# A change to a kernel

A Trainium2 kernel in Tile. Each change is traced through the code before it is run; then its result is given, and at the end why.

## The inputs

The reference program's inputs, by name, type and shape:

~~~text
L0_attn_u: float32 [2, 1024, 128]
L0_attn_W_in: float32 [772, 128]
L0_attn_conv_w: float32 [512, 4]
L0_attn_conv_b: float32 [512]
L0_attn_dt_bias: float32 [4]
L0_attn_A_log: float32 [4]
L0_attn_D: float32 [4]
L0_attn_norm_weight: float32 [256]
L0_attn_W_out: float32 [128, 256]
L0_ffn_w1: float32 [8, 128, 64]
L0_ffn_b1: float32 [8, 64]
L0_ffn_w2: float32 [8, 64, 128]
L0_ffn_b2: float32 [8, 128]
L0_ffn_centroids: float32 [8, 128]
L0_ffn_w_route: float32 [8, 128]
L1_attn_Wq: float32 [128, 128]
L1_attn_Wk: float32 [128, 128]
L1_attn_Wv: float32 [128, 128]
L1_attn_Wb: float32 [128]
L1_attn_ln_g: float32 [128]
L1_attn_ln_b: float32 [128]
L1_ffn_router_w: float32 [8, 128]
L1_ffn_experts_bias: float32 [8]
L1_ffn_w1: float32 [8, 128, 256]
L1_ffn_w3: float32 [8, 128, 256]
L1_ffn_w2: float32 [8, 256, 128]
L1_ffn_sw1: float32 [1, 128, 256]
L1_ffn_sw3: float32 [1, 128, 256]
L1_ffn_sw2: float32 [1, 256, 128]
L2_attn_ln_g: float32 [128]
L2_attn_ln_b: float32 [128]
L2_attn_w_qkv: float32 [128, 384]
L2_attn_b_qkv: float32 [384]
L2_attn_w_gate: float32 [128, 128]
L2_attn_b_gate: float32 [128]
L2_attn_w_proj: float32 [128, 128]
L2_attn_b_proj: float32 [128]
L2_ffn_norm1_w: float32 [128]
L2_ffn_Wq: float32 [128, 128]
L2_ffn_Wk: float32 [128, 32]
L2_ffn_Wv: float32 [128, 32]
L2_ffn_Wo: float32 [128, 128]
L2_ffn_norm2_w: float32 [128]
L2_ffn_router_w: float32 [128, 8]
L2_ffn_router_b: float32 [8]
L2_ffn_W1: float32 [8, 128, 512]
L2_ffn_b1: float32 [8, 512]
L2_ffn_W2: float32 [8, 128, 512]
L2_ffn_b2: float32 [8, 512]
L2_ffn_W3: float32 [8, 512, 128]
L2_ffn_b3: float32 [8, 128]
L3_attn_norm_w: float32 [128]
L3_attn_op_w: float32 [128, 128]
L3_attn_op_b: float32 [128]
L3_attn_f_in_w: float32 [514, 64]
L3_attn_f_conv_w: float32 [384, 4]
L3_attn_f_conv_b: float32 [384]
L3_attn_f_dt_bias: float32 [2]
L3_attn_f_A_log: float32 [2]
L3_attn_f_D: float32 [2]
L3_attn_f_gnorm_w: float32 [128]
L3_attn_f_outp_w: float32 [64, 128]
L3_attn_b_in_w: float32 [514, 64]
L3_attn_b_conv_w: float32 [384, 4]
L3_attn_b_conv_b: float32 [384]
L3_attn_b_dt_bias: float32 [2]
L3_attn_b_A_log: float32 [2]
L3_attn_b_D: float32 [2]
L3_attn_b_gnorm_w: float32 [128]
L3_attn_b_outp_w: float32 [64, 128]
L3_ffn_router_w: float32 [16, 128]
L3_ffn_router_bias: float32 [16]
L3_ffn_up_proj: float32 [16, 128, 64]
L3_ffn_gate_proj: float32 [16, 128, 64]
L3_ffn_down_proj: float32 [16, 64, 128]
L3_ffn_sh_gate: float32 [128, 128]
L3_ffn_sh_up: float32 [128, 128]
L3_ffn_sh_down: float32 [128, 128]
~~~

## The kernel

This version passes the check below. Parts that the changes do not touch are left out, as marked.

~~~python
from contextlib import ExitStack
import numpy as np
import concourse.bacc as bacc
import concourse.bass as bass
import concourse.tile as tile
from concourse import mybir
from concourse.bass_utils import run_bass_kernel_spmd
F32 = mybir.dt.float32
F32R = mybir.dt.float32r
AF = mybir.ActivationFunctionType
ALU = mybir.AluOpType
AX = mybir.AxisListType
PSUM = bass.MemoryType.PSUM
P = 128
NB, SEQ = 2, 1024
T = NB * SEQ
NT = T // P
TPB = SEQ // P
G = 4
NG = NT // G
BIG = 1e30
class Pack:
    def __init__(self):
        self.parts, self.at, self.n = [], {}, 0
    def add(self, name, a):
        a = np.asarray(a)
        rows, dims = a.shape[0], a.shape[1:]
        flat = np.zeros((P, int(np.prod(dims))), np.float32)
        flat[:rows] = a.reshape(rows, -1)
        self.at[name] = (rows, self.n, dims)
        self.parts.append(flat)
        self.n += flat.shape[1]
    def array(self):
        return np.ascontiguousarray(np.concatenate(self.parts, axis=1))
class View:
    def __init__(self, t, pack):
        self.t, self.at = t, pack.at
    def __getitem__(self, name):
        rows, off, dims = self.at[name]
        n = int(np.prod(dims))
        ap = self.t[:rows, off : off + n]
        if len(dims) == 2:
            ap = ap.rearrange("p (a b) -> p a b", b=dims[1])
        elif len(dims) == 3:
            ap = ap.rearrange("p (a b c) -> p a b c", b=dims[1], c=dims[2])
        return ap
def rows_to_all(v):
    v = np.asarray(v).reshape(-1)
    return np.broadcast_to(v, (P, v.shape[0]))
def per_channel(v, blocks):
    v = np.asarray(v)
    v = v.reshape((blocks, P) + v.shape[1:])
    return np.moveaxis(v, 0, 1)
# ... lines 54 to 69 left out
        same = row // (2 * b) == col // (2 * b)
# ... lines 71 to 79 left out
    half = P // 2
# ... lines 81 to 104 left out
def pack_l1(i):
    k = Pack()
    k.add("wq", i["L1_attn_Wq"])
    k.add("wkvb", np.concatenate([np.asarray(i["L1_attn_Wk"]), np.asarray(i["L1_attn_Wv"]), np.asarray(i["L1_attn_Wb"])[:, None]], 1))
    k.add("g", rows_to_all(i["L1_attn_ln_g"]))
    k.add("b", rows_to_all(i["L1_attn_ln_b"]))
    k.add("wr", np.asarray(i["L1_ffn_router_w"]).T)
    k.add("br", rows_to_all(i["L1_ffn_experts_bias"]))
    return k
# ... lines 114 to 157 left out
class Kern:
    def __init__(self, tc, c):
        self.tc, self.nc, self.c = tc, tc.nc, c
        self.turn = 0
    def copy(self, out, in_):
        self.turn += 1
        if self.turn % 2:
            self.nc.scalar.copy(out, in_)
        else:
            self.nc.vector.tensor_copy(out, in_)
    def mm(self, out, lhsT, rhs, start=True, stop=True):
        self.nc.tensor.matmul(out, lhsT=lhsT, rhs=rhs, start=start, stop=stop)
    def to_feature_major(self, ps, src, dst, g):
        pt = ps.tile([P, G, P], F32, name="tp", tag="ps")
        for j in range(G):
            self.nc.tensor.transpose(pt[:, j, :], src(g * G + j), self.c["ident"])
        self.copy(dst[:, g * G * P : (g + 1) * G * P], pt.rearrange("p a b -> p (a b)"))
    def rsqrt(self, out, in_, mul, eps):
        nc = self.nc
        nc.vector.tensor_scalar(out, in_, mul, eps, ALU.mult, ALU.add)
        nc.scalar.activation(out, out, AF.Sqrt)
        nc.vector.reciprocal(out, out)
    def moments(self, pool, src, n, eps, tag):
        nc = self.nc
        mv = pool.tile([P, n, 2], F32, name=tag + "mv", tag=tag + "mv")
        rs = pool.tile([P, n], F32, name=tag + "rs", tag=tag + "rs")
        for j in range(n):
            st = pool.tile([P, 6], F32, name=tag + "st", tag=tag + "st", bufs=4)
            nc.vector.bn_stats(st, src(j))
            nc.vector.bn_aggr(mv[:, j, :], st)
        self.rsqrt(rs, mv[:, :, 1], 1.0, eps)
        return mv, rs
    def normalise(self, pool, ps, x, xn, xT):
        for g in range(NG):
            mv, rs = self.moments(pool, lambda j: x[:, g * G + j, :], G, 1e-5, "ln")
            for j in range(G):
                i = g * G + j
                self.nc.vector.tensor_scalar(xn[:, i, :], x[:, i, :], mv[:, j, 0:1], rs[:, j : j + 1], ALU.subtract, ALU.mult)
            self.to_feature_major(ps, lambda i: xn[:, i, :], xT, g)
    def sumsq(self, pool, out, in_):
        junk = pool.tile([P, in_.free_size()], F32, name="junk", tag="junk", bufs=2)
        self.nc.scalar.activation(junk, in_, AF.Square, accum_out=out)
    def softplus(self, pool, out, x, shape):
        nc = self.nc
        t = lambda n: pool.tile(shape, F32, name="sp" + n, tag="sp" + n)
# ... lines 203 to 215 left out
    def top2(self, pool, lg, E):
# ... lines 217 to 220 left out
        for n in range(2):
            t = lambda s, w: pool.tile(w, F32, name=f"r{s}{n}", tag=f"r{s}{n}")
# ... lines 223 to 229 left out
            if n == 0:
                rest = pool.tile(big, F32, name="rrest", tag="rrest")
# ... lines 232 to 234 left out
    def top2_weights(self, pool, lg, E):
# ... lines 236 to 238 left out
        d = pool.tile([P, NT], F32, name="rd", tag="rd")
        w = pool.tile([P, NT], F32, name="rw", tag="rw")
        comb = pool.tile(big, F32, name="comb", tag="comb")
# ... lines 242 to 250 left out
    def logits(self, pool, ps, xT, w, bias, E):
        pl = ps.tile([P, NT, E], F32, name="plg", tag="ps")
        for i in range(NT):
            self.mm(pl[:, i, :], xT[:, i * P : (i + 1) * P], w)
        lg = pool.tile([P, NT, E], F32, name="lg", tag="lg")
        self.nc.vector.tensor_add(lg, pl, bias.unsqueeze(1).to_broadcast([P, NT, E]))
        return lg
    def expert_bias(self, pool, ps, comb, bias, acc, add):
        E = 8
        for g in range(NG):
            pt = ps.tile([P, G, P], F32, name="pct", tag="ps")
            for j in range(G):
                self.mm(pt[:E, j, :], comb[:, g * G + j, :], self.c["ident"])
            ct = pool.tile([E, G, P], F32, name="combT", tag="combT", bufs=2)
            self.copy(ct, pt[:E])
            pb = ps.tile([P, G, P], F32, name="pcb", tag="ps")
# ... lines 267 to 273 left out
    def add_scaled(self, acc, i, out, w):
        self.nc.vector.scalar_tensor_tensor(acc[:, i, :], out, w, acc[:, i, :], ALU.mult, ALU.add)
    def mamba(self, pool, ps, m):
        nc, c = self.nc, self.c
        H, back, xT, d = m["H"], m["back"], m["xT"], m["tag"]
        CX = 64 * H
        nx = CX // P
        nblk = nx + 2
        upto, after = (c["ge"], c["lt"]) if back else (c["le"], c["gt"])
        NH = NT * H
        sz = pool.tile([P, NT, CX], F32, name=d + "sz", tag=d + "sz")
        dtr = pool.tile([P, NT, H], F32, name=d + "dtr", tag=d + "dtr")
        for i in range(NT):
            pz = ps.tile([P, CX + H], F32, name="pz", tag="ps")
# ... lines 288 to 290 left out
        small = lambda n: pool.tile([P, NT, H], F32, name=d + n, tag=d + n)
        dt, dA = small("dt"), small("dA")
        self.softplus(pool, dt, dtr, [P, NT, H])
        na = pool.tile([P, H], F32, name=d + "na", tag=d + "na")
# ... lines 295 to 297 left out
        pc = ps.tile([P, 3, NH], F32, name="pc", tag="ps")
# ... lines 299 to 301 left out
        cA = pool.tile([P, NT, H], F32, name=d + "cA", tag=d + "cA")
        ex = pool.tile([P, 3, NT, H], F32, name=d + "ex", tag=d + "ex")
# ... lines 304 to 306 left out
        yd = pool.tile([P, NT, H], F32, name=d + "rv", tag=d + "rv")
        nc.vector.tensor_mul(yd, ex[:, 1], dt)
        for b in range(NB):
            xr = pool.tile([P, nblk, SEQ + 3], F32, name="xr", tag="xr")
            xs = pool.tile([P, nblk, SEQ], F32, name="xs", tag="xs")
# ... lines 312 to 314 left out
            for k in range(nblk):
                for h in range(SEQ // 512):
                    px = ps.tile([P, 512], F32, name="px", tag="ps")
# ... lines 318 to 326 left out
            for n, t in enumerate(order):
# ... lines 328 to 332 left out
                pt = ps.tile([P, nx + 1, P], F32, name="pt", tag="ps")
                for k in range(nx + 1):
                    nc.tensor.transpose(pt[:, k, :], xs[:, k, now], c["ident"])
                px = pt[:, :nx, :].rearrange("p a b -> p (a b)").rearrange("p (h q) -> p h q", q=64)
                xdt = pool.tile(wide, F32, name="xdt", tag="xdt", bufs=2)
                nc.vector.tensor_mul(xdt, px, col(dt))
                y = pool.tile(wide, F32, name="y", tag="y", bufs=2)
                nc.vector.tensor_mul(y, px, m["D"].unsqueeze(2).to_broadcast(wide))
                pcb = ps.tile([P, P], F32, name="pcb", tag="ps")
                self.mm(pcb, Bf, Cf)
                cb = pool.tile([P, P], F32, name="cbm", tag="cbm", bufs=2)
                nc.vector.tensor_mul(cb, pcb, upto)
                lay = [P, H, P]
                da = pool.tile(lay, F32, name="da", tag="da", bufs=2)
                nc.gpsimd.tensor_mul(da, upto.unsqueeze(1).to_broadcast(lay), dA[:, i, :].unsqueeze(2).to_broadcast(lay))
                pd = ps.tile(lay, F32, name="pd", tag="ps")
                self.mm(pd.rearrange("p a b -> p (a b)"), c["ones"], da.rearrange("p a b -> p (a b)"))
                M = pool.tile(lay, F32, name="M", tag="M", bufs=2)
# ... lines 351 to 354 left out
                py = ps.tile([P, 2, CX], F32, name="py", tag="ps")
# ... lines 356 to 358 left out
                if state is not None:
                    self.mm(py[:, 1, :], Cf, state.rearrange("p h q -> p (h q)"))
                    yi = pool.tile(wide, F32, name="yi", tag="yi", bufs=2)
                    nc.vector.tensor_mul(yi, py[:, 1, :].rearrange("p (h q) -> p h q", q=64), col(eA))
                    nc.gpsimd.tensor_add(y, y, yi)
                if n < TPB - 1:
                    Bt = pool.tile([P, P], F32, name="Bt", tag="Bt", bufs=2)
                    nc.scalar.copy(Bt, pt[:, nx, :])
                    xst = pool.tile(wide, F32, name="xst", tag="xst", bufs=2)
                    nc.vector.tensor_mul(xst, px, col(yd))
                    pst = ps.tile([P, CX], F32, name="pst", tag="ps")
                    self.mm(pst, Bt, xst.rearrange("p h q -> p (h q)"))
                    p3 = pst.rearrange("p (h q) -> p h q", q=64)
                    new = pool.tile(wide, F32, name="state", tag="state", bufs=3)
# ... lines 373 to 381 left out
    def project_out(self, pool, ps, i, y, nx, w, out):
        nc = self.nc
        pt = ps.tile([P, nx, P], F32, name="pyt", tag="ps")
        for k in range(nx):
            nc.tensor.transpose(pt[:, k, :], y[:, k * P : (k + 1) * P], self.c["ident"])
        yT = pool.tile([P, nx, P], F32, name="yT", tag="yT", bufs=2)
        self.copy(yT, pt)
        po = ps.tile([P, P], F32, name="pyo", tag="ps")
        for k in range(nx):
            self.mm(po, yT[:, k, :], w[:, k, :], k == 0, k == nx - 1)
        self.copy(out, po)
def grp(a, g):
    return a[:, g * G : (g + 1) * G, :]
def layer0(K, x, xn, xT, w):
    nc, tc, c = K.nc, K.tc, K.c
    with ExitStack() as es:
        pa = es.enter_context(tc.tile_pool(name="a0", bufs=1))
        pf = es.enter_context(tc.tile_pool(name="f0", bufs=1))
        sa = es.enter_context(tc.tile_pool(name="sa0", bufs=5, space=PSUM))
        sf = es.enter_context(tc.tile_pool(name="sf0", bufs=3, space=PSUM))
        K.normalise(pf, sf, x, xn, xT)
        s = pa.tile([P, NT, P], F32, name="s")
        ssq = pa.tile([P, NT], F32, name="ssq")
        wo = pa.tile([P, 2, P], F32, name="wo")
        for k in range(2):
            nc.vector.tensor_scalar_mul(wo[:, k, :], w["wo"][:, k, :], w["nw"][:, k : k + 1])
        def out(i, y):
            K.sumsq(pa, ssq[:, i : i + 1], y)
            K.project_out(pa, sa, i, y, 2, wo, s[:, i, :])
        K.mamba(pa, sa, dict(H=4, back=False, xT=xT, tag="m", wz=w["wz"], wx=w["wx"], cw=w["cw"], cb=w["cb"], dt_bias=w["dt_bias"], A_log=w["A_log"], D=w["D"], out=out))
        K.rsqrt(ssq, ssq, 1.0 / 256, 1e-5)
        cs = pf.tile([8, 1], F32, name="cs")
        cn = pf.tile([8, P], F32, name="cn")
# ... lines 415 to 419 left out
        pcn = sf.tile([P, 8], F32, name="pcn", tag="ps")
        K.mm(pcn, cn, c["ident"][:8, :8])
        wr = pf.tile([P, 16], F32, name="wr")
        nc.vector.tensor_copy(wr[:, :8], pcn)
        nc.vector.tensor_copy(wr[:, 8:], w["wr"])
        rn = pf.tile([P, NT], F32, name="rn")
# ... lines 426 to 430 left out
        pl = sf.tile([P, NT, 16], F32, name="pl", tag="ps")
# ... lines 432 to 434 left out
        lg = pf.tile(big, F32, name="lg")
        nc.vector.tensor_mul(lg, pl[:, :, :8], rn.unsqueeze(2).to_broadcast(big))
        nc.vector.tensor_add(lg, lg, pl[:, :, 8:])
        (m1, _), (m2, _) = K.top2(pf, lg, 8)
        keep = pf.tile(big, F32, name="keep")
        gates = pf.tile(big, F32, name="gates")
# ... lines 441 to 444 left out
        gs = pf.tile([P, NT], F32, name="gs")
# ... lines 446 to 448 left out
        acc = pf.tile([P, NT, P], F32, name="acc")
        K.expert_bias(pf, sf, gates, w["b2"], acc, None)
        for g in range(NG):
            hT = pf.tile([P, 4, 512], F32, name="hT", bufs=2)
            for k in range(4):
                ph = sf.tile([P, 512], F32, name="ph", tag="ps")
                K.mm(ph, w["w1"][:, k * P : (k + 1) * P], xT[:, g * 512 : (g + 1) * 512])
                nc.scalar.activation(hT[:, k, :], ph, AF.Gelu, bias=w["b1"][:, k : k + 1])
            for j in range(G):
                i = g * G + j
                po = [sf.tile([P, 4, P], F32, name="po", tag="ps") for _ in range(2)]
# ... lines 460 to 471 left out
def layer1(K, x, xn, xT, w, inp):
    nc, tc, c = K.nc, K.tc, K.c
    four = [P, G, P]
    with ExitStack() as es:
        pa = es.enter_context(tc.tile_pool(name="a1", bufs=1))
        pg = es.enter_context(tc.tile_pool(name="g1", bufs=1))
        pf = es.enter_context(tc.tile_pool(name="f1", bufs=1))
        sa = es.enter_context(tc.tile_pool(name="sa1", bufs=4, space=PSUM))
        sf = es.enter_context(tc.tile_pool(name="sf1", bufs=4, space=PSUM))
        K.normalise(pf, sf, x, xn, xT)
        big = lambda n: pa.tile([P, NT, P], F32, name=n)
        kn, qT, WT, TV, AT, o = big("kn"), big("qT"), big("WT"), big("TV"), big("AT"), big("o")
        for g in range(NG):
            tmp = lambda n, bufs=1: pg.tile(four, F32, name=n, tag=n, bufs=bufs)
            flat = lambda a: a.rearrange("p a b -> p (a b)")
            kr, vb, kb = tmp("kr"), tmp("vb"), tmp("kb")
            beta = pg.tile([P, G], F32, name="beta", bufs=2)
            kk = pg.tile([P, G], F32, name="kk", bufs=2)
            for j in range(G):
                i = g * G + j
                pk = sa.tile([P, 257], F32, name="pk", tag="ps")
# ... lines 493 to 506 left out
            pq = sa.tile([P, 512], F32, name="pq", tag="ps")
# ... lines 508 to 510 left out
            for src, dst in ((kg, kT), (kb, kbT)):
                pt = sa.tile(four, F32, name="pkt", tag="ps")
                for j in range(G):
                    nc.tensor.transpose(pt[:, j, :], src[:, j, :], c["ident"])
                K.copy(dst, pt)
            LT = tmp("LT")
            pl = sa.tile(four, F32, name="pLT", tag="ps")
# ... lines 518 to 520 left out
            pl = sa.tile(four, F32, name="pAT", tag="ps")
# ... lines 522 to 525 left out
            for lv in range(7):
# ... lines 527 to 529 left out
                if lv == 0:
                    nc.vector.tensor_sub(TTn, c["ident"].unsqueeze(1).to_broadcast(four), Lm)
                    pt = sa.tile(four, F32, name="pT0", tag="ps")
                    for j in range(G):
                        nc.tensor.transpose(pt[:, j, :], TTn[:, j, :], c["ident"])
                    Tm = tmp("T", 2)
                    K.copy(Tm, pt)
                    TT = TTn
                    continue
                pu = sa.tile(four, F32, name="pU", tag="ps")
                for j in range(G):
                    K.mm(pu[:, j, :], Lm[:, j, :], Tm[:, j, :])
                U = tmp("U", 2)
                K.copy(U, pu)
                pt = sa.tile(four, F32, name="pTT", tag="ps")
# ... lines 545 to 547 left out
                if lv < 6:
                    pt = sa.tile(four, F32, name="pT", tag="ps")
# ... lines 550 to 554 left out
                TT = TTn
            pt = sa.tile(four, F32, name="pW", tag="ps")
# ... lines 557 to 559 left out
            pt = sa.tile(four, F32, name="pTV", tag="ps")
# ... lines 561 to 563 left out
        S = [None] * NB
        for t in range(TPB):
            for b in range(NB):
                i = b * TPB + t
                po = sa.tile([P, P], F32, name="pO", tag="ps")
                if t == 0:
                    u = TV[:, i, :]
                else:
                    pw = sa.tile([P, P], F32, name="pWS", tag="ps")
                    K.mm(pw, WT[:, i, :], S[b])
                    u = pg.tile([P, P], F32, name="u", tag="u", bufs=4)
# ... lines 575 to 578 left out
                if t < TPB - 1:
                    psn = sa.tile([P, P], F32, name="pS", tag="ps")
                    K.mm(psn, kn[:, i, :], u)
                    Sn = pg.tile([P, P], F32, name="S", tag="S", bufs=4)
# ... lines 583 to 595 left out
        acc = pf.tile([P, NT, P], F32, name="acc")
        for e in range(-1, 8):
            w1, w3, w2 = (inp[n][e] if e >= 0 else inp["s" + n][0] for n in ("w1", "w3", "w2"))
            t13 = pf.tile([P, 2, 256], F32, name="t13", bufs=3)
            t2 = pf.tile([P, 2, P], F32, name="t2", bufs=3)
# ... lines 601 to 603 left out
            for g in range(NG):
                rhs = xT[:, g * 512 : (g + 1) * 512]
                hT = pf.tile([P, 2, 512], F32, name="hT", bufs=2)
                for k in range(2):
                    pgt = sf.tile([P, 512], F32, name="pgt", tag="ps")
                    put = sf.tile([P, 512], F32, name="put", tag="ps")
                    K.mm(pgt, t13[:, 0, k * P : (k + 1) * P], rhs)
                    K.mm(put, t13[:, 1, k * P : (k + 1) * P], rhs)
                    sg = pf.tile([P, 512], F32, name="sg", bufs=2)
                    nc.scalar.activation(sg, pgt, AF.Silu)
                    nc.vector.tensor_mul(hT[:, k, :], sg, put)
                po = sf.tile(four, F32, name="po", tag="ps")
# ... lines 616 to 627 left out
def layer2(K, x, xn, xT, w, inp):
    nc, tc, c = K.nc, K.tc, K.c
    four = [P, G, P]
    flat = lambda a: a.rearrange("p a b -> p (a b)")
    with ExitStack() as es:
        keep = es.enter_context(tc.tile_pool(name="k2", bufs=1))
        s = keep.tile([P, NT, P], F32, name="s")
        h = keep.tile([P, NT, P], F32, name="h")
        with ExitStack() as e1:
            pa = e1.enter_context(tc.tile_pool(name="a2", bufs=1))
            pf = e1.enter_context(tc.tile_pool(name="f2", bufs=1))
            sm = e1.enter_context(tc.tile_pool(name="sm2", bufs=2, space=PSUM))
            sf = e1.enter_context(tc.tile_pool(name="sf2", bufs=3, space=PSUM))
            so = e1.enter_context(tc.tile_pool(name="so2", bufs=1, space=PSUM))
            K.normalise(pf, sf, x, xn, xT)
            linear_attention(K, pa, sf, xn, xT, w, s)
            softmax_attention(K, pf, sf, sm, so, xn, w, h)
        with ExitStack() as e2:
            pf = e2.enter_context(tc.tile_pool(name="m2", bufs=1))
            sf = e2.enter_context(tc.tile_pool(name="sm2", bufs=8, space=PSUM))
            hT = pf.tile([P, T], F32, name="hnT")
            rs = pf.tile([P, NT], F32, name="rs")
            for g in range(NG):
# ... lines 651 to 653 left out
                hn = pf.tile(four, F32, name="hn", bufs=2)
# ... lines 655 to 659 left out
            acc = pf.tile([P, NT, P], F32, name="acc")
            K.expert_bias(pf, sf, comb, w["b3"], acc, h)
            for e in range(8):
                t1 = pf.tile([P, 512], F32, name="t1", bufs=3)
                t2 = pf.tile([P, 512], F32, name="t2", bufs=3)
                t3 = pf.tile([P, 4, P], F32, name="t3", bufs=3)
# ... lines 666 to 668 left out
                for g in range(NG):
                    rhs = hT[:, g * 512 : (g + 1) * 512]
                    hh = pf.tile([P, 4, 512], F32, name="hh", bufs=2)
                    for k in range(4):
                        at = slice(e * 4 + k, e * 4 + k + 1)
                        p1 = sf.tile([P, 512], F32, name="p1", tag="ps")
                        p2 = sf.tile([P, 512], F32, name="p2", tag="ps")
                        K.mm(p1, t1[:, k * P : (k + 1) * P], rhs)
                        K.mm(p2, t2[:, k * P : (k + 1) * P], rhs)
                        sg = pf.tile([P, 512], F32, name="sg", bufs=3)
                        nc.scalar.activation(sg, p1, AF.Silu, bias=w["b1"][:, at])
                        nc.vector.scalar_tensor_tensor(hh[:, k, :], p2, w["b2"][:, at], sg, ALU.add, ALU.mult)
                    po = sf.tile(four, F32, name="po", tag="ps")
# ... lines 682 to 690 left out
def linear_attention(K, pa, sa, xn, xT, w, s):
    nc, c = K.nc, K.c
    four = [P, G, P]
    run = None
    for g in range(NG):
        two = lambda n, shape, bufs=1: pa.tile(shape, F32, name=n, tag=n, bufs=bufs)
# ... lines 697 to 702 left out
        pt = sa.tile(four, F32, name="pxl", tag="ps")
        for j in range(G):
            nc.tensor.transpose(pt[:, j, :], xl[:, j, :], c["ident"])
# ... lines 706 to 709 left out
        for j in range(G):
            i = g * G + j
            pq = sa.tile([P, 512], F32, name="pqg", tag="ps")
# ... lines 713 to 724 left out
        ao = two("ao", four)
        for j in range(G):
# ... lines 727 to 731 left out
            kv = pa.tile([P, 1152], F32, name="kv", tag="kv", bufs=3)
# ... lines 733 to 735 left out
            prod = pa.tile([P, 144, 8], F32, name="prod", tag="prod", bufs=2)
            for a, b in ((0, 512), (512, 1024), (1024, 1152)):
                pc = sa.tile([P, 512], F32, name="pcum", tag="ps")[:, : b - a]
# ... lines 739 to 748 left out
            elif i % TPB < TPB - 1:
                new = pa.tile([P, 1152], F32, name="run", tag="run", bufs=2)
                nc.gpsimd.tensor_add(new, run, kv)
                run = new
            nd = pa.tile([P, 144], F32, name="nd", tag="nd", bufs=2)
# ... lines 754 to 757 left out
        pt = sa.tile(four, F32, name="pao", tag="ps")
        for j in range(G):
            nc.tensor.transpose(pt[:, j, :], ao[:, j, :], c["ident"])
        aT = two("aT", four)
        K.copy(aT, pt)
        pp = sa.tile(four, F32, name="pproj", tag="ps")
# ... lines 764 to 766 left out
def softmax_attention(K, pf, sf, sm, so, xn, w, h):
    nc, c = K.nc, K.c
    four = [P, G, P]
    scale = float(np.float32(1.0) / np.sqrt(np.float32(8.0)))
    ident = pf.tile([P, P], F32R, name="identR")
    nc.vector.tensor_copy(ident, c["ident"])
    ones = pf.tile([P, P], F32R, name="onesR")
    nc.vector.tensor_copy(ones, c["ones"])
    nge = pf.tile([P, P], F32R, name="ngeR")
    nc.vector.tensor_copy(nge, c["nge"])
    nle = pf.tile(four, F32R, name="nleR")
    nc.vector.tensor_copy(nle, c["nle"].unsqueeze(1).to_broadcast(four))
    mp = [pf.tile(four, F32R, name=f"mp{n}") for n in range(2)]
    for t in mp:
        nc.vector.memset(t.bitcast(F32), 0.0)
    def parts(dst, src, low):
        high = pf.tile([P, 512], F32R, name="high", tag="high", bufs=2)
        nc.scalar.copy(high, src)
        nc.vector.scalar_tensor_tensor(dst, high.bitcast(F32), low, src, ALU.mult, ALU.add)
    def scores(qT, kT, sb):
        now = slice(sb * P, (sb + 1) * P)
        W = (sb + 1) * P
        chunks = [(a, min(512, W - a)) for a in range(0, W, 512)]
        mx = pf.tile([P, len(chunks), 4, 4], F32, name=f"mx{len(chunks)}", bufs=2)
        for j in range(4):
            for n, (a, m) in enumerate(chunks):
                for half in range(2):
                    pm = sm.tile([P, 2, 512], F32, name="pm", tag="pm")
                    for r in range(2):
                        g = 2 * half + r
                        rows = slice(32 * g, 32 * g + 32)
                        K.mm(pm[:, r, :m], qT[rows, j, now], kT[rows, a : a + m], True, a + m < W)
                    if a + m == W:
                        for r in range(2):
                            K.mm(pm[:, r, m - P : m], ident, nge, False, True)
                    nc.vector.tensor_reduce(mx[:, n, j, 2 * half : 2 * half + 2], pm[:, :, :m], AX.X, ALU.max)
        top = mx[:, 0]
        if len(chunks) > 1:
            top = pf.tile([P, 4, 4], F32, name="top", bufs=2)
            nc.vector.tensor_max(top, mx[:, 0], mx[:, 1])
        m = mp[sb % 2].rearrange("p j (g r) -> p j g r", r=32)
        nc.vector.tensor_scalar_mul(m[:, :, :, 0], top, -1.0)
        nc.vector.scalar_tensor_tensor(m[:, :, :, 1], top, -1.0, m[:, :, :, 0].bitcast(F32), ALU.mult, ALU.subtract)
        pt = sf.tile(four, F32, name="pmt", tag="ps")
        for j in range(4):
            K.mm(pt[:, j, :], mp[sb % 2][:, j, :], ident)
        mT = pf.tile(four, F32R, name="mT", bufs=2)
        nc.scalar.copy(mT, pt)
        return mT
    for b in range(NB):
        xrT = pf.tile([P, SEQ], F32, name="xrT")
        rs = pf.tile([P, TPB], F32, name="ars")
        for g in range(TPB // G):
# ... lines 820 to 824 left out
            xw = pf.tile(four, F32, name="xw", bufs=2)
# ... lines 826 to 831 left out
            xr = pf.tile(four, F32, name="xr", bufs=2)
            t2 = pf.tile([P, G, 64], F32, name="t2", bufs=2)
            t3 = pf.tile([P, G, 64], F32, name="t3", bufs=2)
# ... lines 835 to 840 left out
            K.to_feature_major(sf, lambda i: xr[:, i % G, :], xrT, g)
        qT = pf.tile([P, 4, SEQ], F32R, name="qT")
        kT = pf.tile([P, SEQ], F32R, name="kT")
        va = pf.tile([P, TPB, 4, 32], F32, name="va")
        nc.gpsimd.memset(va, 0.0)
        nc.gpsimd.memset(va[:, :, :, 8], 1.0)
        for g in range(TPB // G):
            cols = slice(g * 512, (g + 1) * 512)
            pk = sf.tile([P, 512], F32, name="pk", tag="ps")
            K.mm(pk, w["wk"], xrT[:, cols])
            parts(kT[:, cols], pk, c["klow"])
            for j in range(4):
                pq = sf.tile([P, 512], F32, name="pq", tag="ps")
                K.mm(pq, w["wq"][:, j, :], xrT[:, cols])
                parts(qT[:, j, cols], pq, c["qlow"])
            pv = sf.tile([P, G, 32], F32, name="pv", tag="ps")
# ... lines 857 to 860 left out
        for sb in range(TPB):
            i = b * TPB + sb
            now = slice(sb * P, (sb + 1) * P)
            mT = scores(qT, kT, sb)
            po = so.tile([P, 4, P], F32, name="pat", tag="pat")
            behind = None
            for tb in range(sb + 2):
                ahead = []
                for g in range(4) if tb <= sb else ():
                    rows, two = slice(32 * g, 32 * g + 32), slice(32 * g, 32 * g + 2)
                    psc = sf.tile(four, F32, name="psc", tag="ps")
                    K.mm(psc, kT[rows, tb * P : (tb + 1) * P], qT[rows, :, now], True, False)
                    K.mm(psc, ones[two, :], mT[two, :, :], False, tb < sb)
                    if tb == sb:
                        K.mm(psc, ident, nle, False, True)
                    pr = pf.tile(four, F32, name="pr", bufs=6)
                    nc.scalar.activation(pr, psc, AF.Exp, scale=scale)
                    ahead.append(pr)
                for g, pr in enumerate(behind or ()):
                    K.mm(po[32 * g : 32 * g + 32], va[:, tb - 1, g, :], pr, tb == 1, tb == sb + 1)
                behind = ahead
            ao = pf.tile(four, F32, name="ao", bufs=2)
            nc.scalar.copy(ao, po)
            pt = sf.tile(four, F32, name="pat2", tag="ps")
            for j in range(4):
                nc.tensor.transpose(pt[:, j, :], ao[:, j, :], c["ident"])
            hv = pt.rearrange("p j (g r) -> p g j r", r=32)
            rec = pf.tile([P, 4, 4], F32, name="rec", bufs=2)
            nc.vector.reciprocal(rec, hv[:, :, :, 8])
            at = pf.tile([P, P], F32, name="at", bufs=2)
            nc.vector.tensor_mul(at.rearrange("p (g j d) -> p g j d", j=4, d=8), hv[:, :, :, :8], rec.unsqueeze(3).to_broadcast([P, 4, 4, 8]))
            pt = sf.tile([P, P], F32, name="patT", tag="ps")
            nc.tensor.transpose(pt, at, c["ident"])
            aT = pf.tile([P, P], F32, name="aT", bufs=2)
            nc.scalar.copy(aT, pt)
            ph = sf.tile([P, P], F32, name="pho", tag="ps")
            K.mm(ph, aT, w["wo"])
            nc.vector.tensor_add(h[:, i, :], ph, xn[:, i, :])
def layer3(K, x, xn, xT, w, inp, out):
    nc, tc, c = K.nc, K.tc, K.c
    four = [P, G, P]
    with ExitStack() as es:
        pa = es.enter_context(tc.tile_pool(name="a3", bufs=1))
        pf = es.enter_context(tc.tile_pool(name="f3", bufs=1))
        sa = es.enter_context(tc.tile_pool(name="sa3", bufs=4, space=PSUM))
        sf = es.enter_context(tc.tile_pool(name="sf3", bufs=4, space=PSUM))
        gate = pf.tile([P, 9, P], F32, name="gate")
        up = pf.tile([P, 9, P], F32, name="up")
        down = pf.tile([P, 9, P], F32, name="down")
# ... lines 910 to 915 left out
        xrT = pa.tile([P, T], F32, name="xrT")
        rs = pa.tile([P, NT], F32, name="ars")
        for g in range(NG):
# ... lines 919 to 922 left out
            xw = pa.tile(four, F32, name="xw")
# ... lines 924 to 928 left out
        for n, d in enumerate("fb"):
            rows = slice(64 * n, 64 * n + 64)
            pw = sa.tile([P, P], F32, name="pwo", tag="ps")
            K.mm(pw, w["outp"][rows, :], w["opT"][rows, :])
            wo = pa.tile([P, 1, P], F32, name=d + "wo")
            nc.vector.tensor_scalar_mul(wo[:, 0, :], pw, w[d + "nw"])
            s = pa.tile([P, NT, P], F32, name=d + "s")
            ssq = pa.tile([P, NT], F32, name=d + "ssq")
            def done(i, y, s=s, ssq=ssq, wo=wo):
                K.sumsq(pa, ssq[:, i : i + 1], y)
                K.project_out(pa, sa, i, y, 1, wo, s[:, i, :])
# ... lines 940 to 949 left out
        acc = pf.tile([P, NT, P], F32, name="acc")
        for g in range(NG):
            rhs = xT[:, g * 512 : (g + 1) * 512]
            hT = pf.tile([P, 9, 512], F32, name="hT")
            for k in range(9):
                pgt = sf.tile([P, 512], F32, name="pgt", tag="ps")
                put = sf.tile([P, 512], F32, name="put", tag="ps")
                K.mm(pgt, gate[:, k, :], rhs)
                K.mm(put, up[:, k, :], rhs)
                sg = pf.tile([P, 512], F32, name="sg", bufs=2)
                nc.scalar.activation(sg, pgt, AF.Silu)
                nc.vector.tensor_mul(hT[:, k, :], sg, put)
            po = sf.tile(four, F32, name="psh", tag="ps")
# ... lines 963 to 965 left out
            for j in range(G):
                i = g * G + j
                for k0 in (0, 4):
                    po = [sf.tile([P, 4, P], F32, name="po", tag="ps") for _ in range(2)]
# ... lines 970 to 982 left out
def build(tc, io, packs):
    nc = tc.nc
    with ExitStack() as ctx:
        pool = ctx.enter_context(tc.tile_pool(name="const", bufs=1))
        x = pool.tile([P, NT, P], F32, name="x")
        src = io["x"].rearrange("b (t p) d -> p (b t) d", p=P)
        for g in range(NG):
            nc.sync.dma_start(grp(x, g), src[:, g * G : (g + 1) * G, :])
        xn = pool.tile([P, NT, P], F32, name="xn")
        xT = pool.tile([P, T], F32, name="xT")
        def load(into, n):
            t = into.tile([P, packs[n].n], F32, name="w_" + n)
            nc.scalar.dma_start(t, io[n])
            return View(t, packs[n])
        K = Kern(tc, load(pool, "c"))
        with tc.tile_pool(name="const0", bufs=1) as pool0:
# ... lines 999 to 1004 left out
def kernel(**inputs):
# ... lines 1006 to 1013 left out
    io = {n: nc.dram_tensor(f"in_{n}", a.shape, F32, kind="ExternalInput").ap() for n, a in arrays.items()}
    io["out"] = nc.dram_tensor("out", (NB, SEQ, P), F32, kind="ExternalOutput").ap()
# ... lines 1016 to 1020 left out
~~~

## The check

Each version is built for the chip and then run in the instruction-level simulator with its race detector on. The run must end, and the outputs must be finite and agree with the reference within bounds. A version can fail by a data race, a semaphore race, a deadlock, NaN or inf, wrong values, a read of memory that it has not written, or a refusal by the build. The simulator fills memory that was never written with NaN and refuses most reads of bytes that still belong to an earlier tile. Tile gives a tile its slot at its first write; tiles of one tag take their slots in the order in which the code first writes them, while other ready work may be reordered; a deadlock over slots is found when the kernel is built.

## Change 1, to the kernel above

~~~diff
--- before.py
+++ after.py
@@ -634,17 +634,19 @@
         s = keep.tile([P, NT, P], F32, name="s")
         h = keep.tile([P, NT, P], F32, name="h")
         with ExitStack() as e1:
-            pa = e1.enter_context(tc.tile_pool(name="a2", bufs=1))
             pf = e1.enter_context(tc.tile_pool(name="f2", bufs=1))
             sm = e1.enter_context(tc.tile_pool(name="sm2", bufs=2, space=PSUM))
-            sf = e1.enter_context(tc.tile_pool(name="sf2", bufs=3, space=PSUM))
+            sc = e1.enter_context(tc.tile_pool(name="sc2", bufs=3, space=PSUM))
             so = e1.enter_context(tc.tile_pool(name="so2", bufs=1, space=PSUM))
-            K.normalise(pf, sf, x, xn, xT)
-            linear_attention(K, pa, sf, xn, xT, w, s)
-            softmax_attention(K, pf, sf, sm, so, xn, w, h)
+            K.normalise(pf, sc, x, xn, xT)
+            with tc.manual_schedule(engines={mybir.EngineType.PE}):
+                softmax_attention(K, pf, sm, sc, so, xn, w, h)
         with ExitStack() as e2:
+            pa = e2.enter_context(tc.tile_pool(name="a2", bufs=1))
             pf = e2.enter_context(tc.tile_pool(name="m2", bufs=1))
-            sf = e2.enter_context(tc.tile_pool(name="sm2", bufs=8, space=PSUM))
+            sa = e2.enter_context(tc.tile_pool(name="sa2", bufs=3, space=PSUM))
+            sf = e2.enter_context(tc.tile_pool(name="sf2", bufs=5, space=PSUM))
+            linear_attention(K, pa, sa, xn, xT, w, s)
             hT = pf.tile([P, T], F32, name="hnT")
             rs = pf.tile([P, NT], F32, name="rs")
             for g in range(NG):
@@ -764,56 +766,19 @@
         for j in range(G):
             K.mm(pp[:, j, :], aT[:, j, :], w["wp"])
         nc.vector.tensor_add(grp(s, g), pp, w["bp"].unsqueeze(1).to_broadcast(four))
-def softmax_attention(K, pf, sf, sm, so, xn, w, h):
-    nc, c = K.nc, K.c
-    four = [P, G, P]
-    scale = float(np.float32(1.0) / np.sqrt(np.float32(8.0)))
-    ident = pf.tile([P, P], F32R, name="identR")
-    nc.vector.tensor_copy(ident, c["ident"])
-    ones = pf.tile([P, P], F32R, name="onesR")
-    nc.vector.tensor_copy(ones, c["ones"])
-    nge = pf.tile([P, P], F32R, name="ngeR")
-    nc.vector.tensor_copy(nge, c["nge"])
-    nle = pf.tile(four, F32R, name="nleR")
-    nc.vector.tensor_copy(nle, c["nle"].unsqueeze(1).to_broadcast(four))
-    mp = [pf.tile(four, F32R, name=f"mp{n}") for n in range(2)]
-    for t in mp:
-        nc.vector.memset(t.bitcast(F32), 0.0)
-    def parts(dst, src, low):
-        high = pf.tile([P, 512], F32R, name="high", tag="high", bufs=2)
-        nc.scalar.copy(high, src)
-        nc.vector.scalar_tensor_tensor(dst, high.bitcast(F32), low, src, ALU.mult, ALU.add)
-    def scores(qT, kT, sb):
-        now = slice(sb * P, (sb + 1) * P)
-        W = (sb + 1) * P
-        chunks = [(a, min(512, W - a)) for a in range(0, W, 512)]
-        mx = pf.tile([P, len(chunks), 4, 4], F32, name=f"mx{len(chunks)}", bufs=2)
-        for j in range(4):
-            for n, (a, m) in enumerate(chunks):
-                for half in range(2):
-                    pm = sm.tile([P, 2, 512], F32, name="pm", tag="pm")
-                    for r in range(2):
-                        g = 2 * half + r
-                        rows = slice(32 * g, 32 * g + 32)
-                        K.mm(pm[:, r, :m], qT[rows, j, now], kT[rows, a : a + m], True, a + m < W)
-                    if a + m == W:
-                        for r in range(2):
-                            K.mm(pm[:, r, m - P : m], ident, nge, False, True)
-                    nc.vector.tensor_reduce(mx[:, n, j, 2 * half : 2 * half + 2], pm[:, :, :m], AX.X, ALU.max)
-        top = mx[:, 0]
-        if len(chunks) > 1:
-            top = pf.tile([P, 4, 4], F32, name="top", bufs=2)
-            nc.vector.tensor_max(top, mx[:, 0], mx[:, 1])
-        m = mp[sb % 2].rearrange("p j (g r) -> p j g r", r=32)
-        nc.vector.tensor_scalar_mul(m[:, :, :, 0], top, -1.0)
-        nc.vector.scalar_tensor_tensor(m[:, :, :, 1], top, -1.0, m[:, :, :, 0].bitcast(F32), ALU.mult, ALU.subtract)
-        pt = sf.tile(four, F32, name="pmt", tag="ps")
-        for j in range(4):
-            K.mm(pt[:, j, :], mp[sb % 2][:, j, :], ident)
-        mT = pf.tile(four, F32R, name="mT", bufs=2)
-        nc.scalar.copy(mT, pt)
-        return mT
-    for b in range(NB):
+class Attention:
+    def __init__(self, K, pf, sm, sc, so, xn, w, h, shared, b):
+        self.K, self.pf, self.sm, self.sc, self.so, self.xn, self.w, self.h, self.b = K, pf, sm, sc, so, xn, w, h, b
+        self.ident, self.ones, self.nge, self.nle, self.mp = shared
+        self.mT = {}
+    def parts(self, dst, src, low):
+        high = self.pf.tile([P, 512], F32R, name="high", tag="high", bufs=2)
+        self.K.nc.scalar.copy(high, src)
+        self.K.nc.vector.scalar_tensor_tensor(dst, high.bitcast(F32), low, src, ALU.mult, ALU.add)
+    def prepare(self):
+        K, pf, sc, xn, w, b = self.K, self.pf, self.sc, self.xn, self.w, self.b
+        nc, c = K.nc, K.c
+        four = [P, G, P]
         xrT = pf.tile([P, SEQ], F32, name="xrT")
         rs = pf.tile([P, TPB], F32, name="ars")
         for g in range(TPB // G):
@@ -838,64 +803,193 @@
             nc.gpsimd.tensor_mul(xr[:, :, 64:], xe, sin)
             nc.gpsimd.tensor_mul(t3, xo, cos)
             nc.gpsimd.tensor_add(xr[:, :, 64:], xr[:, :, 64:], t3)
-            K.to_feature_major(sf, lambda i: xr[:, i % G, :], xrT, g)
-        qT = pf.tile([P, 4, SEQ], F32R, name="qT")
-        kT = pf.tile([P, SEQ], F32R, name="kT")
-        va = pf.tile([P, TPB, 4, 32], F32, name="va")
+            K.to_feature_major(sc, lambda i: xr[:, i % G, :], xrT, g)
+        self.qT = qT = pf.tile([P, 4, SEQ], F32R, name="qT", bufs=2)
+        self.kT = kT = pf.tile([P, SEQ], F32R, name="kT", bufs=2)
+        self.va = va = pf.tile([P, TPB, 4, 32], F32, name="va", bufs=2)
         nc.gpsimd.memset(va, 0.0)
         nc.gpsimd.memset(va[:, :, :, 8], 1.0)
         for g in range(TPB // G):
             cols = slice(g * 512, (g + 1) * 512)
-            pk = sf.tile([P, 512], F32, name="pk", tag="ps")
+            pk = sc.tile([P, 512], F32, name="pk", tag="ps")
             K.mm(pk, w["wk"], xrT[:, cols])
-            parts(kT[:, cols], pk, c["klow"])
+            self.parts(kT[:, cols], pk, c["klow"])
             for j in range(4):
-                pq = sf.tile([P, 512], F32, name="pq", tag="ps")
+                pq = sc.tile([P, 512], F32, name="pq", tag="ps")
                 K.mm(pq, w["wq"][:, j, :], xrT[:, cols])
-                parts(qT[:, j, cols], pq, c["qlow"])
-            pv = sf.tile([P, G, 32], F32, name="pv", tag="ps")
+                self.parts(qT[:, j, cols], pq, c["qlow"])
+            pv = sc.tile([P, G, 32], F32, name="pv", tag="ps")
             for j in range(G):
                 i = g * G + j
                 K.mm(pv[:, j, :], xrT[:, i * P : (i + 1) * P], w["wv"])
             nc.vector.tensor_copy(va[:, g * G : (g + 1) * G, :, :8], pv.rearrange("p t (g d) -> p t g d", d=8))
+    @staticmethod
+    def chunks(sb):
+        return [(a, min(512, sb * P - a)) for a in range(0, sb * P, 512)]
+    @staticmethod
+    def heads(m):
+        return min(4, 1 << (512 // m).bit_length() - 1)
+    def maxima(self, sb):
+        K, pf, sm, sc, qT, kT = self.K, self.pf, self.sm, self.sc, self.qT, self.kT
+        nc = K.nc
+        four = [P, G, P]
+        now = slice(sb * P, (sb + 1) * P)
+        chunks = self.chunks(sb)
+        mx = pf.tile([P, 1 + len(chunks), 4, 4], F32, name=f"mx{len(chunks)}", bufs=2)
+        for half in range(2):
+            pm = sm.tile([P, 2, 4, P], F32, name="pmd", tag="pm")
+            for r in range(2):
+                K.mm(pm[:, r], self.ident, self.nge, True, False)
+            for j in range(4):
+                for r in range(2):
+                    rows = slice(64 * half + 32 * r, 64 * half + 32 * r + 32)
+                    K.mm(pm[:, r, j, :], qT[rows, j, now], kT[rows, now], False, j == 3)
+            nc.vector.tensor_reduce(mx[:, 0, 2 * half : 2 * half + 2, :], pm, AX.X, ALU.max)
+            yield
+        for n, (a, m) in enumerate(chunks):
+            for half in range(2):
+                k = self.heads(m)
+                for j0 in range(0, 4, k):
+                    pm = sm.tile([P, 2, 512], F32, name="pm", tag="pm")
+                    for j in range(k):
+                        for r in range(2):
+                            rows = slice(64 * half + 32 * r, 64 * half + 32 * r + 32)
+                            K.mm(pm[:, r, j * m : (j + 1) * m], qT[rows, j0 + j, now], kT[rows, a : a + m])
+                    nc.vector.tensor_reduce(mx[:, n + 1, 2 * half : 2 * half + 2, j0 : j0 + k], pm[:, :, : k * m].rearrange("p r (j m) -> p r j m", m=m), AX.X, ALU.max)
+                    yield
+        top = mx[:, 0]
+        for n in range(len(chunks)):
+            new = pf.tile([P, 4, 4], F32, name="top", bufs=2)
+            nc.vector.tensor_max(new, top, mx[:, n + 1])
+            top = new
+        top = top.rearrange("p g j -> p j g")
+        mp = self.mp[sb % 2]
+        m = mp.rearrange("p j (g r) -> p j g r", r=32)
+        nc.vector.tensor_scalar_mul(m[:, :, :, 0], top, -1.0)
+        nc.vector.scalar_tensor_tensor(m[:, :, :, 1], top, -1.0, m[:, :, :, 0].bitcast(F32), ALU.mult, ALU.subtract)
+        yield
+        pt = sc.tile(four, F32, name="pmt", tag="ps")
+        for j in range(4):
+            K.mm(pt[:, j, :], mp[:, j, :], self.ident)
+        self.mT[sb] = pf.tile(four, F32R, name="mT", bufs=3)
+        nc.scalar.copy(self.mT[sb], pt)
+    def weights(self, sb, tb, gs, fill=None):
+        K, pf, sc, qT, kT = self.K, self.pf, self.sc, self.qT, self.kT
+        nc = K.nc
+        four = [P, G, P]
+        scale = float(np.float32(1.0) / np.sqrt(np.float32(8.0)))
+        now = slice(sb * P, (sb + 1) * P)
+        psc = {g: sc.tile(four, F32, name="psc", tag="ps") for g in gs}
+        if tb == sb:
+            for g in gs:
+                K.mm(psc[g], self.ident, self.nle, True, False)
+        for g in gs:
+            rows = slice(32 * g, 32 * g + 32)
+            K.mm(psc[g], kT[rows, tb * P : (tb + 1) * P], qT[rows, :, now], tb < sb, False)
+        if fill:
+            next(fill, None)
+        for g in gs:
+            two = slice(32 * g, 32 * g + 2)
+            K.mm(psc[g], self.ones[two, :], self.mT[sb][two, :, :], False, True)
+        out = []
+        for g in gs:
+            pr = pf.tile(four, F32, name="pr", bufs=10)
+            nc.scalar.activation(pr, psc[g], AF.Exp, scale=scale)
+            out.append(pr)
+        return out
+    def values(self, po, sb, tb, prs):
+        for g, pr in enumerate(prs):
+            self.K.mm(po[32 * g : 32 * g + 32], self.va[:, tb, g, :], pr, tb == 0, tb == sb)
+    def close(self, sb, po):
+        K, pf, sc, w = self.K, self.pf, self.sc, self.w
+        nc, c = K.nc, K.c
+        i = self.b * TPB + sb
+        four = [P, G, P]
+        ao = pf.tile(four, F32, name="ao", bufs=2)
+        nc.vector.tensor_copy(ao, po)
+        yield
+        pt = sc.tile(four, F32, name="pat2", tag="ps")
+        for j in range(4):
+            nc.tensor.transpose(pt[:, j, :], ao[:, j, :], c["ident"])
+        hv = pt.rearrange("p j (g r) -> p g j r", r=32)
+        rec = pf.tile([P, 4, 4], F32, name="rec", bufs=2)
+        nc.vector.reciprocal(rec, hv[:, :, :, 8])
+        at = pf.tile([P, P], F32, name="at", bufs=2)
+        nc.vector.tensor_mul(at.rearrange("p (g j d) -> p g j d", j=4, d=8), hv[:, :, :, :8], rec.unsqueeze(3).to_broadcast([P, 4, 4, 8]))
+        yield
+        pt = sc.tile([P, P], F32, name="patT", tag="ps")
+        nc.tensor.transpose(pt, at, c["ident"])
+        aT = pf.tile([P, P], F32, name="aT", bufs=2)
+        nc.scalar.copy(aT, pt)
+        yield
+        ph = sc.tile([P, P], F32, name="pho", tag="ps")
+        K.mm(ph, aT, w["wo"])
+        nc.vector.tensor_add(self.h[:, i, :], ph, self.xn[:, i, :])
+def softmax_attention(K, pf, sm, sc, so, xn, w, h):
+    nc, c = K.nc, K.c
+    four = [P, G, P]
+    ident = pf.tile([P, P], F32R, name="identR")
+    nc.vector.tensor_copy(ident, c["ident"])
+    ones = pf.tile([P, P], F32R, name="onesR")
+    nc.vector.tensor_copy(ones, c["ones"])
+    nge = pf.tile(four, F32R, name="ngeR")
+    nc.vector.tensor_copy(nge, c["nge"].unsqueeze(1).to_broadcast(four))
+    nle = pf.tile(four, F32R, name="nleR")
+    nc.vector.tensor_copy(nle, c["nle"].unsqueeze(1).to_broadcast(four))
+    mp = [pf.tile(four, F32R, name=f"mp{n}") for n in range(2)]
+    for t in mp:
+        nc.vector.memset(t.bitcast(F32), 0.0)
+    seqs = [Attention(K, pf, sm, sc, so, xn, w, h, (ident, ones, nge, nle, mp), b) for b in range(NB)]
+    def all_maxima():
+        for b in range(NB):
+            for sb in range(TPB):
+                yield from seqs[b].maxima(sb)
+    count = lambda sb: 3 + sum(8 // Attention.heads(m) for _, m in Attention.chunks(sb))
+    fill = all_maxima()
+    seqs[0].prepare()
+    steps = [(b, sb, tb) for b in range(NB) for sb in range(TPB) for tb in range(sb + 1)]
+    need, total = [], 0
+    for b in range(NB):
         for sb in range(TPB):
-            i = b * TPB + sb
-            now = slice(sb * P, (sb + 1) * P)
-            mT = scores(qT, kT, sb)
+            total += count(sb)
+            need.append((36 * b + sb * (sb + 1) // 2, total))
+    done = 0
+    closing = iter(())
+    behind = None
+    def advance(n):
+        nonlocal done
+        for _ in range(n):
+            next(fill, None)
+            done += 1
+    advance(need[2][1] + 1)
+    for s, (b, sb, tb) in enumerate(steps):
+        if (b, sb, tb) == (0, 6, 0):
+            seqs[1].prepare()
+        A = seqs[b]
+        want = max((-(-(t + 1 - done) // max(1, at - 2 - s)) for at, t in need if at - 2 > s), default=0)
+        late = max((t + 1 - done for at, t in need if at - 2 <= s), default=0)
+        n = max(want, late, 0)
+        if tb == 0:
             po = so.tile([P, 4, P], F32, name="pat", tag="pat")
-            behind = None
-            for tb in range(sb + 2):
-                ahead = []
-                for g in range(4) if tb <= sb else ():
-                    rows, two = slice(32 * g, 32 * g + 32), slice(32 * g, 32 * g + 2)
-                    psc = sf.tile(four, F32, name="psc", tag="ps")
-                    K.mm(psc, kT[rows, tb * P : (tb + 1) * P], qT[rows, :, now], True, False)
-                    K.mm(psc, ones[two, :], mT[two, :, :], False, tb < sb)
-                    if tb == sb:
-                        K.mm(psc, ident, nle, False, True)
-                    pr = pf.tile(four, F32, name="pr", bufs=6)
-                    nc.scalar.activation(pr, psc, AF.Exp, scale=scale)
-                    ahead.append(pr)
-                for g, pr in enumerate(behind or ()):
-                    K.mm(po[32 * g : 32 * g + 32], va[:, tb - 1, g, :], pr, tb == 1, tb == sb + 1)
-                behind = ahead
-            ao = pf.tile(four, F32, name="ao", bufs=2)
-            nc.scalar.copy(ao, po)
-            pt = sf.tile(four, F32, name="pat2", tag="ps")
-            for j in range(4):
-                nc.tensor.transpose(pt[:, j, :], ao[:, j, :], c["ident"])
-            hv = pt.rearrange("p j (g r) -> p g j r", r=32)
-            rec = pf.tile([P, 4, 4], F32, name="rec", bufs=2)
-            nc.vector.reciprocal(rec, hv[:, :, :, 8])
-            at = pf.tile([P, P], F32, name="at", bufs=2)
-            nc.vector.tensor_mul(at.rearrange("p (g j d) -> p g j d", j=4, d=8), hv[:, :, :, :8], rec.unsqueeze(3).to_broadcast([P, 4, 4, 8]))
-            pt = sf.tile([P, P], F32, name="patT", tag="ps")
-            nc.tensor.transpose(pt, at, c["ident"])
-            aT = pf.tile([P, P], F32, name="aT", bufs=2)
-            nc.scalar.copy(aT, pt)
-            ph = sf.tile([P, P], F32, name="pho", tag="ps")
-            K.mm(ph, aT, w["wo"])
-            nc.vector.tensor_add(h[:, i, :], ph, xn[:, i, :])
+        prs = A.weights(sb, tb, (0, 1))
+        advance(min(n, 1))
+        prs += A.weights(sb, tb, (2,))
+        if behind:
+            behind()
+        prs += A.weights(sb, tb, (3,))
+        advance(n - 1)
+        next(closing, None)
+        def behind(A=A, po=po, sb=sb, tb=tb, prs=prs):
+            nonlocal closing
+            A.values(po, sb, tb, prs)
+            if tb == sb:
+                for _ in closing:
+                    pass
+                closing = A.close(sb, po)
+                next(closing)
+    behind()
+    for _ in closing:
+        pass
 def layer3(K, x, xn, xT, w, inp, out):
     nc, tc, c = K.nc, K.tc, K.c
     four = [P, G, P]
~~~

### Trace

1. Hunks in order.
 - `layer2`: pool `a2` moves to `e2`. PSUM in `e1` becomes `sm2` 2, `sc2` 3, `so2` 1. `softmax_attention` runs under `tc.manual_schedule(engines={mybir.EngineType.PE})`. `linear_attention` moves to `e2` with `sa2` 3 and `sf2` 5.
 - `Attention.prepare`: `qT`, `kT`, `va` get `bufs=2`.
 - `maxima`: a generator over `sm` tag `pm`, ending in `pmt` (tag `ps` of `sc`) and `mT` with `bufs=3`.
 - `weights`: up to two `psc` of tag `ps` open together; `pr` has `bufs=10`.
 - `values` and `close`: `po`, `ao`, `pat2`, `patT`, `pho`.
 - `softmax_attention`: `need`, `advance`, `behind`, `closing`.

2. PSUM banks. A `pm` is 2·512·4 = 4 KiB, two banks, and two slots make 4. With `sc` 3 and `so` 1 the total is 8. In `e2`, 3 + 5 = 8. Both fit the 8 banks that the Trainium skill's PSUM page gives.

3. Accumulation in `pmd`. Does a start flag erase another group? `K.mm(pm[:, r], self.ident, self.nge, True, False)` covers a whole 2 KiB bank, then four matmuls with start False add into its 128-column parts. One row group, 64·half+32·r, serves each bank, so no other row tile writes there. In the later chunks each matmul has start True on disjoint columns, and none adds afterwards. The PSUM page says the flag clears bits, not data. That closes it.

4. `heads`: the subtraction binds before the shift. m=128 gives 1<<2 = 4, m=256 gives 2, m=384 and m=512 give 1. `k*m` is at most 512. `mx` has index 0 for the diagonal and n+1 per chunk, all written before `top`; its axes (g, j) are turned by `rearrange("p g j -> p j g")`, as `m` needs. Values agree.

5. In `weights`, with tb == sb the mask opens the group and `kT` adds; otherwise `kT` opens. `ones` closes it. `fill` is never passed, so its branch is idle. Sums match the old ones.

6. `po` has one slot. For a new block, its first write is in `behind` of tb=0, one step later than the previous block's last `values` and `next(closing)`, which emits the `ao` copy. The single slot is therefore released by instructions that stand earlier. No cycle.

7. Counts of yields: `3 + sum(8 // heads)` gives 3, 5, 7, 11, 11, 13, 15, 19 for sb 0..7. Running totals for b=0: 3, 8, 15, 26, 37, 50, 65, 84; for b=1: 87, 92, 99, 110, 121, 134, 149, 168. Call total+1 runs a block's `pmt` matmuls and its `mT` copy. Starting steps: 0, 1, 3, 6, 10, 15, 21, 28, then 36, 37, 39, 42, 46, 51, 57, 64.

8. First trips. `advance(need[2][1] + 1)` gives done=16, so three `mT` are written and all three slots are full. At s=0, block 3 asks ceil((27-16)/4)=3, and the last block asks ceil((169-16)/62)=3, so n=3. The maximum stays 3 through s=21: done is 28 after s=3, 40 after s=7, 52 after s=11, 67 after s=16, 79 after s=20, 82 after s=21.

9. Is `seqs[1].qT` read before `prepare`? Call 85 first enters `seqs[1].maxima(0)`. It falls in s=22, while `prepare` is at s=21, where (0, 6, 0) stands. Closed by that one step.

10. Can an `mT` copy wait on PE work that stands later? For block 3, call 27 is in s=3, and it takes block 0's slot, last read at s=0. Block 4: s=7 against reads at s=1..2. Block 5: s=11 against 3..5. Block 6: s=16 against 6..9. Block 7: s=22 against 10..14. First block of b=1 (call 88, s=23) against 15..20. All good so far.

11. Further on. After s=22 done is 85; n=3 holds to s=28: 88, 91, 94, 97, 100, 103. Call 93 at s=25 is `pmt` of (1,1), whose `mT` needs the slot of (0,6), read until s=27. One `sc` slot is held by it; two remain, enough for `psc` 0 and 1. It ends after s=27.

12. Call 100, at the end of s=27, is `pmt` of (1,2). The three `mT` slots then hold (0,7), (1,0) and (1,1). Reads of (0,7) run over s=28..35, those of the other two are at s=36 and later. So `nc.scalar.copy(self.mT[sb], pt)` cannot start, and this `pmt` keeps one `sc` slot until after s=35.

13. Rates then: s=29 gives (169-103)/33 = 2, done=105; s=30 gives 64/32 = 2, 107; s=31 gives 62/31 = 2, 109; s=32 gives 60/30 = 2, 111. Other blocks ask at most 2. Call 111, from `advance(n - 1)` at the end of s=32, is `pmt` of (1,3). Its `mT` comes after that of (1,2) and needs (1,0) released, read at s=36. A second `sc` slot is held.

14. Could `closing` or `mp` relieve this? `closing` of block 6 ended by s=30 and holds nothing. `mp[sb % 2]` only waits for earlier `pmt` matmuls. Neither frees a `pmt`, since only the copy to `mT` reads it.

15. s=33 is (0,7,5). `A.weights(sb, tb, (0, 1))` writes `psc[0]` by its `kT` matmul into the third slot; the next PE instruction is the `kT` matmul into `psc[1]`, with no slot left. The first loop covers all g before the loop with `self.ones[two, :]` that finishes `psc[0]`, so its Exp cannot free the slot. The two `pmt` need reads of `mT` (0,7) at s=33..35, behind the blocked matmul. If the PE order is held as written, as `manual_schedule` on PE states by its name, this is a closed cycle. Reordering the ScalarE copies cannot break it, because the missing `mT` slot depends on PE.

16. Remaining places. `pr` with 10 slots: two steps keep 8 at most. `qT` with two slots serves both sequences. `linear_attention` in `e2` reads `xn` and `xT`, still in the const pool, and writes `s` before the later code; the lines that use `s` are left out. SBUF growth from the doubled tiles (16+4+4 KiB) and `pr` (8 KiB) is offset by `a2` leaving `e1`.

17. Weighing: values, banks and `prepare` order hold. The pacing outruns the three `mT` slots around the change of sequence, and two parked `pmt` leave one `sc` slot for a pair of `psc`. The cycle does not depend on timing. The remaining doubt is what the builder's manual schedule does with PE order. The forecast is a deadlock over slots, found when the kernel is built.

Verdict before the run: it deadlocks (chance of passing: 12 in 100).

### Result

The version deadlocked.

~~~text
DeadlockException: Deadlock detected!
Tile mT_6086 (needed by I-6087, InstTensorCopy from kernel.py::875) is waiting for a slot of tag 'mT' (without tag= or offset=, a tile's tag is its name) of pool 'f2' (bufs=3); all of that tag's slots are held by mT_5805, mT_5867, mT_5974.
Tile psc_6309 (needed by I-6311, InstMatmult from kernel.py::169) is waiting for a slot of tag 'ps' of pool 'sc2' (bufs=3); all of that tag's slots are held by pmt_6081, pmt_6288, psc_6308.
If the tiles on a line above must be live at the same time, raise bufs= for their tag or give some of them another tag.
  line 1110, in kernel: with tile.TileContext(nc) as tc:
~~~

## Trying a fix

Steps 12, 13 and 15 found this fault: `mT_6086` is the copy for (1,2), `pmt_6081` and `pmt_6288` are the two parked tiles, and `psc_6308` and `psc_6309` are the pair of (0,7,5). The slots `mT_5805`, `mT_5867`, `mT_5974` belong to (0,7), (1,0), (1,1); `bufs=3` is the changed line at fault.

~~~diff
--- before.py
+++ after.py
@@ -872,5 +872,5 @@
         for j in range(4):
             K.mm(pt[:, j, :], mp[:, j, :], self.ident)
-        self.mT[sb] = pf.tile(four, F32R, name="mT", bufs=3)
+        self.mT[sb] = pf.tile(four, F32R, name="mT", bufs=5)
         nc.scalar.copy(self.mT[sb], pt)
     def weights(self, sb, tb, gs, fill=None):
~~~

With five slots (1,2) reuses (0,5), last read at s=20, and (1,3), made at s=32, reuses (0,6), last read at s=27. Call 122 at s=38 reuses (0,7), read until s=35; calls 135, 150 and 169, at s=44, 52 and 61, also reuse finished blocks. No `pmt` stays parked. Two more tiles cost 4 KiB per partition, likely covered by moving `a2`. The left-out uses of `s` and the unseen values remain the risk, so a pass is likely. Chance of passing: 85 in 100.

The patched version passed the check.

The run confirms that the ordering finishes with five `mT` slots and that the values agree; the patched version was not run on a chip. The patch cures the fault for the check and adds no order: the run-ahead of `fill` stays whole. It gives up 4 KiB per partition. The pacing in `want` could instead be held back until a slot is free. That `a2` leaves room was a guess at left-out lines.

## Why change 1 failed

The rule, from the message and the check's text, is that a tile waits until its tag has a free slot. Under a held PE order, a read that would free it must not stand behind work that needs the parked tile's bank. Before the change, `scores(qT, kT, sb)` ran just before its own block, so with `bufs=2` each `mT` copy waited only for reads already written, and no `pmt` stayed parked.

On a chip. The build stops while the instructions are being ordered, so no program exists and nothing reaches a chip.

The trace in hindsight. The forecast was right, and by the real cause. Steps 12, 13 and 15 decided it. Recounting `need` and `done` gives the same values, 100 after s=27 and 111 after s=32.

Step 3 is false: "One row group, 64·half+32·r, serves each bank". The opening `K.mm(pm[:, r], self.ident, self.nge, True, False)` contracts over all 128 partitions into the same bank. It plays no part in this failure.

Step 15 inferred the PE order from the name `manual_schedule`; the message, with one `psc` held and the next waiting, agrees. Step 16 guessed that `a2` leaving offsets the SBUF growth, since most of that pool's lines are left out; the patched version shows that the space suffices, even with `bufs=5` on `mT`.

To carry over. When a generator runs ahead of its consumer under a fixed PE order, count at every step the live result tiles against their `bufs`. For each result that must wait, subtract the PSUM slot its source keeps, and check that the pair of tiles opened together still fits.
